# Two cross-attention layers, each followed by a mixture-of-experts feed-forward block

A Trainium2 kernel in raw Bass, and a series of changes to it. Each change is traced through the code, then its result is given.

One list, `schedule`, is built in Python, and the PE, ACT, DVE and Pool each walk it in order, emitting their own part of every item; SP issues most loads and most of the final stores. With these inputs B is 8, C is 128, SK is 120, INNER is 1024, E is 8, HID0 is 256 and HID1 is 512, so the first attention runs in `STEPS` = 32 steps. `plan` gives every PSUM result a bank and a fill number, and `bank_full` and `bank_read` order its producer, its reader and the next fill of that bank. Many F32 operands are split into `_hi` and `_lo` parts and multiplied as three products. SBUF is allocated as a stack: tensors made with `sb1` are released when their block closes, and tensors allocated afterwards take the same bytes, so program order and semaphores must keep old readers ahead of new writers.

## The inputs

The reference program's inputs, by name, type and shape:

~~~text
x: float32 [8, 128, 128]
ctx_1024: float32 [8, 120, 128]
g_xattn: float32 [2]
g_ffn: float32 [2]
L0_xattn_ln_gamma: float32 [128]
L0_xattn_ln_beta: float32 [128]
L0_xattn_w_q: float32 [128, 1024]
L0_xattn_w_kv: float32 [128, 2048]
L0_xattn_w_out: float32 [1024, 128]
L0_xattn_b_out: float32 [128]
L0_xattn_gate: float32 [1]
L0_ffn_gate_w: float32 [128, 8]
L0_ffn_gate_b: float32 [8]
L0_ffn_w1: float32 [8, 128, 256]
L0_ffn_b1: float32 [8, 256]
L0_ffn_w2: float32 [8, 256, 128]
L0_ffn_b2: float32 [8, 128]
L1_xattn_Wq: float32 [128, 128]
L1_xattn_bq: float32 [128]
L1_xattn_Wk: float32 [128, 128]
L1_xattn_bk: float32 [128]
L1_xattn_Wv: float32 [128, 128]
L1_xattn_bv: float32 [128]
L1_ffn_Wr1: float32 [128, 32]
L1_ffn_br1: float32 [32]
L1_ffn_Wr2: float32 [32, 8]
L1_ffn_br2: float32 [8]
L1_ffn_Ws1: float32 [128, 512]
L1_ffn_bs1: float32 [512]
L1_ffn_Ws2: float32 [512, 128]
L1_ffn_bs2: float32 [128]
L1_ffn_We1: float32 [8, 128, 512]
L1_ffn_be1: float32 [8, 512]
L1_ffn_We2: float32 [8, 512, 128]
L1_ffn_be2: float32 [8, 128]
~~~

## The kernel

This version passes the check below. Parts that the changes do not touch are left out, as marked.

~~~python
import concourse.bass as bass
from concourse import mybir
from contextlib import ExitStack
F32 = mybir.dt.float32
F32R = mybir.dt.float32r
BF16 = mybir.dt.bfloat16
I32 = mybir.dt.int32
U32 = mybir.dt.uint32
ALU = mybir.AluOpType
ACT = mybir.ActivationFunctionType
AX = mybir.AxisListType.X
BANKS = 8
EPS = 1e-5
def flamingo_kernel(nc: bass.Bass, t, out: bass.AP):
    B, TOK, C = t["x"].shape
    SK = t["ctx_1024"].shape[1]
    INNER = t["L0_xattn_w_q"].shape[1]
    DH = 64
    H = INNER // DH
    CH = INNER // 128
    N = B * TOK
    HALF = N // 2
    HB = B // 2
    KHALF = HB * SK
    SCALE0 = float(DH) ** -0.5
    SCALE1 = float(C) ** -0.5
    E = t["L0_ffn_w1"].shape[0]
    HID0 = t["L0_ffn_w1"].shape[2]
    HC0 = HID0 // 128
    HID1 = t["L1_ffn_We1"].shape[2]
    HC1 = HID1 // 128
    R1 = t["L1_ffn_Wr1"].shape[1]
    HG = 4
    GROUPS = H // HG
    STEPS = B * GROUPS
    TILES = 2 * HALF // 128 + E - 1
    TG = 4
    TGROUPS = -(-TILES // TG)
    SLOTS = TILES * 128
    PAGES = HALF // 128
    RING = 3
    CW = C + 2
    FREE = 1 + 2 * HALF
    def group_tiles(g):
        return range(TG * g, min(TG * (g + 1), TILES))
    LT, LPV, LY = 3, 4, 7
    X0, X0N = "x", "x normed"
    schedule = []
    def expert_units(p):
        return [(1, p, e) for e in range(E)]
    def route_items(n, p):
        return [("logits", n, p), ("top", n, p), ("hot", n, p), ("weights", n, p), ("wT", n, p), ("b2", n, p)]
    def tile_items(lag=2):
        for j in range(TILES + lag):
            if j < TILES:
                if j % TG == TG - 2 and j // TG + 1 < TGROUPS:
                    schedule.append(("gT", j // TG + 1))
                schedule.append(("upt", j))
            if j >= lag:
                schedule.append(("dnt", j - lag))
    def norm_items(n, p):
        return [("stats", n, p), ("xhat", n, p), ("xT", n, p)]
    AHEAD = 7
    ahead_of_tiles = [(3, 0, E)] + [(3, 0, e) for e in range(AHEAD)]
    behind_tiles = [(3, 1, E)] + [(3, 0, e) for e in range(AHEAD, E)]
    units = expert_units(0) + expert_units(1) + ahead_of_tiles + behind_tiles
    unit_at = {unit: u for u, unit in enumerate(units)}
    chunks_of = {1: HC0, 3: HC1}
    def add_units(mine, between):
        rest = list(between)
        def some():
            if rest:
                schedule.extend(rest.pop(0))
        for n, p, e in mine:
            u = unit_at[(n, p, e)]
            schedule.extend(("up", n, p, e, c) for c in range(chunks_of[n]))
            some()
            if u:
                schedule.append(("down", *units[u - 1]))
            some()
        return rest
    def parts_of(unit):
        return [("part", *unit, i) for i in range(HB)]
    def add_second_units(mine, between, last, into_last):
        rest = list(between)
        summed = []
        def some():
            if rest:
                schedule.extend(rest.pop(0))
        for unit in mine:
            schedule.extend(("up", *unit, c) for c in range(0, HC1 // 2))
            if last is not None and last[0] == 1:
                schedule.append(("down", *last))
                last = None
            schedule.extend(summed)
            some()
            schedule.extend(("up", *unit, c) for c in range(HC1 // 2, HC1))
            some()
            if last is not None:
                schedule.extend(parts_of(last)[0:HB // 2])
                some()
                schedule.extend(parts_of(last)[HB // 2:])
                some()
                summed = [("down", *last)]
            last = unit
        schedule.extend(parts_of(last)[0:HB // 2])
        schedule.extend(summed)
        schedule.extend(into_last)
        schedule.extend(parts_of(last)[HB // 2:])
        schedule.append(("down", *last))
        return rest
    def one_by_one(items):
        return [[item] for item in items]
    schedule += [("ctxT", 0), ("split", "w_v", 0), ("split", "w_v", 1), ("ctxT", 1)]
    schedule += [("v0", 0, 0), ("v0", 0, 1), ("stats", X0, 0), ("v0", 1, 0), ("v0", 1, 1)]
    schedule += [("split", "w_k", 0), ("xhat", X0, 0), ("stats", X0, 1), ("v0", 2, 0), ("v0", 2, 1)]
    schedule += [("stats", X0N, 0), ("split", "w_k", 1), ("xhat", X0, 1), ("v0", 3, 0), ("v0", 3, 1)]
    schedule += [("cols",), ("xhat", X0N, 0), ("stats", X0N, 1), ("v0", 4, 0), ("v0", 4, 1)]
    schedule += [("split", "w_q", 0), ("xhat", X0N, 1), ("split", "w_q", 1)]
    schedule += [("v0", b, p) for b in range(5, B) for p in range(2)]
    for c in range(CH):
        schedule += [("k0", c, p) for p in range(2)]
        schedule += {3: [("xT", 0, 0)], 4: [("xT", 0, 1)], 7: [("xbias", 0)]}.get(c, [])
    schedule += [("q0", c, 0) for c in range(CH)]
    for c in range(CH):
        schedule += [("attend", c), ("q0", c, 1)]
        if c >= 4 and c % 2 == 0:
            schedule.append(("split", "w1", (c - 4) // 2))
    first_done = HB * GROUPS - 1 + LY + 1
    early = first_done - 5
    ahead = {early: ("stats", 1, (0, HB // 2)), early + 1: ("xhat", 1, (0, HB // 2))}
    spaced = dict(zip((0, 1, 4, 7, 8, 9, 10, 12), [("stats", 1, (HB // 2, HB)), ("xhat", 1, (HB // 2, HB)),
                                                   ("xT", 1, 0), *route_items(1, 0)[:-1]]))
    tail = expert_units(0)[:3]
    for i in range(CH, STEPS + LY):
        schedule.append(("attend", i))
        if 4 <= i < 4 + 2 * E and i % 2 == 0:
            schedule.append(("split", "w1", (i - 4) // 2))
        if i in ahead:
            schedule.append(ahead[i])
        if i - first_done in spaced:
            schedule.append(spaced[i - first_done])
        if i in (STEPS, STEPS + 2, STEPS + 4):
            add_units([tail.pop(0)], [])
    n_tail = 3 - len(tail)
    def with_gaps(items, after):
        return [part for item in items for part in ([[item], []] if item[0] in after else [[item]])]
    attend1 = {p: with_gaps(norm_items(2, p) + [("q1", p), ("s1", p), ("s1exp", p), ("pT1", p), ("o1", p)], ("xhat",))
               for p in range(2)}
    into_ff1 = [[("stats", 3, 0)], [("xhat", 3, 0)], [], [], [("xT", 3, 0)], [("r1", 0)],
                [("xbias", 3, 0), ("logits", 3, 0), ("lexp", 3, 0)]]
    splits = [("split", "we1", i) for i in range(E + 1)]
    rest = add_units(expert_units(0)[n_tail:], [[("stats", 1, 1), ("b2", 1, 0)]] + one_by_one(
        [("xhat", 1, 1), ("k1", 0), ("xT", 1, 1), ("logits", 1, 1), ("top", 1, 1), ("v1", 0),
         ("hot", 1, 1), ("weights", 1, 1), ("k1", 1), ("v1", 1), ("wT", 1, 1), ("b2", 1, 1)]))
    chain = [[]] + attend1[0] + into_ff1
    chain = [(rest[k] if k < len(rest) else []) + items for k, items in enumerate(chain)]
    chain = [splits[k:k + 1] + items for k, items in enumerate(chain)]
    chain[0] = [("consts",)] + chain[0]
    rest = add_units(expert_units(1), chain)
# ... lines 161 to 174 left out
    schedule.insert(-1, ("comb",))
    def by_scalar(item):
        return item[0] == "v0" or item[2] == 1 or (item[0] == "q0" and item[1] % 2 == 1)
    def part_key(item):
        _, n, p, e, i = item
        return ("down2" if (n, p, e) == units[-1] and i >= HB // 2 else "down", n, p, e)
    fill_at = {}
    fills_of_bank = [0] * BANKS
    def plan(key, bank):
        fill_at[key] = (bank, fills_of_bank[bank])
        fills_of_bank[bank] += 1
    FILLS = ("ctxT", "cols", "v0", "k0", "xT", "q0", "logits", "wT", "b2", "k1", "v1", "q1", "s1", "pT1", "o1",
             "r1", "up", "rank", "bias", "gT", "upt")
    S0_BANKS = (0, 1, 5, 7)
    turn = downs = 0
    step = -1
    for item in schedule:
        if item[0] in FILLS and 0 <= step < STEPS + LY - 1:
            spare = (4, 6) if item[0] == "q0" else (0, 1) if item[0] == "up" else (6,)
            plan(item, spare[turn % len(spare)])
            turn += 1
        elif item[0] in FILLS:
            plan(item, turn % 6)
            turn += 1
        elif item[0] == "dnt" or (item[0] == "down" and item[1] == 1):
            plan(item, 6 + downs % 2)
            downs += 1
        elif item[0] == "part" and (item[4] == 0 or item[1:] == (*units[-1], HB // 2)):
            plan(part_key(item), 6 + downs % 2)
            downs += 1
        elif item[0] == "attend":
            i = step = item[1]
            if i < STEPS and i % 2 == 0:
                plan(("s0", i), S0_BANKS[i % 4])
                plan(("s0", i + 1), S0_BANKS[i % 4 + 1])
            if 0 <= i - LT < STEPS:
                plan(("pT0", i - LT), 2 + i % 2)
            if 0 <= i - LPV < STEPS and (i - LPV) % 2:
                plan(("o0", i - LPV), 4)
            if 0 <= i - LY < STEPS and (i - LY) % GROUPS == GROUPS - 1:
                plan(("y0", (i - LY) // GROUPS), 6)
    with ExitStack() as ctx:
        def sb(name, shape, dt=F32):
            return ctx.enter_context(nc.sbuf_tensor(f"{name}_sb", shape, dt))
        def sem(name):
            return ctx.enter_context(nc.semaphore(name))
        bank = [ctx.enter_context(nc.psum_tensor(f"bank{i}", [128, 512], F32)) for i in range(BANKS)]
        bank_full = [sem(f"bank_full{i}") for i in range(BANKS)]
        bank_read = [sem(f"bank_read{i}") for i in range(BANKS)]
        def ps(key):
            return bank[fill_at[key][0]]
        def full(key):
            return bank_full[fill_at[key][0]]
        def read(key):
            return bank_read[fill_at[key][0]]
        def wait_full(eng, key):
            b, n = fill_at[key]
            eng.wait_ge(bank_full[b], n + 1)
        def wait_read(eng, key):
            b, n = fill_at[key]
            eng.wait_ge(bank_read[b], n + 1)
        def open_bank(eng, key):
            b, n = fill_at[key]
            if n:
                eng.wait_ge(bank_read[b], n)
            return bank[b]
        x = sb("x", [128, B, C])
        ctx_tok = sb("ctx_tok", [SK, B, C])
        ctxT = sb("ctxT", [C, B * SK])
        xnT_hi, xnT_lo = sb("xnT_hi", [C, N], F32R), sb("xnT_lo", [C, N], F32R)
        xhat_wide = sb("xhat", [128, B, CW])
        xhat = xhat_wide[:, :, 0:C]
        xnT = sb("xnT", [C, N])
        w_q = sb("w_q", [C, INNER])
        w_kv = sb("w_kv", [C, 2 * INNER])
        w_out = sb("w_out", [128, CH, C])
        w1 = sb("w1", [C, E, HID0])
        w2 = sb("w2", [128, E, HC0, C])
        with ExitStack() as turn1:
            def sb1(name, shape, dt=F32):
                return turn1.enter_context(nc.sbuf_tensor(f"{name}_sb", shape, dt))
            w_q_hi, w_q_lo = sb1("w_q_hi", [C, INNER], F32R), sb1("w_q_lo", [C, INNER], F32R)
        we2 = sb("we2", [128, E + 1, HC1, C])
        wqkv1 = sb("wqkv1", [C, 3, C])
        gate_w = sb("gate_w", [C, E])
        wr1 = sb("wr1", [C, R1])
        wr2 = sb("wr2", [R1, E])
        b2_0 = sb("b2_0", [E, C])
        b2_1 = sb("b2_1", [E, C])
        ROW_B1, ROW_BE1, ROW_BS1 = 0, E * HC0, E * HC0 + E * HC1
        ROW_G = ROW_BS1 + HC1
        ROWS = ROW_G + 5
        col_rows_all = sb("col_rows", [128, CW])
        col_rows, zero_rows = col_rows_all[0:ROWS, 0:128], col_rows_all[64:128]
        cols = sb("cols", [128, ROWS])
        GAMMA, BETA, BQ, BK, BR1 = range(ROW_G, ROW_G + 5)
        b_out_row = sb("b_out_row", [128, C])
        bv_row = sb("bv_row", [SK, C])
        bs2_row = sb("bs2_row", [128, C])
        gate_b_row = sb("gate_b_row", [128, E])
        br2_row = sb("br2_row", [128, E])
# ... lines 276 to 279 left out
        iota_e = sb("iota_e", [128, E])
        minus_half = sb("minus_half", [128, B])
        stats = sb("stats", [128, B, 6])
        mv = sb("mv", [128, B, 2])
        veps = sb("veps", [128, B])
        rstd = sb("rstd", [128, B])
        logits = sb("logits", [128, B, E])
        probs = sb("probs", [128, B, E])
        small = sb("small", [128, B])
        small2 = sb("small2", [128, B])
        psum1 = sb("psum1", [128, B])
        top = sb("top", [128, B, 8])
        top_at = sb("top_at", [128, B, 8], U32)
        top_atf = sb("top_atf", [128, B, 8])
        topw = sb("topw", [128, B, 2])
        wts = sb("wts", [128, B, E])
        wtsT = ctx_tok[0:E, :, :].rearrange("p b c -> p (b c)")
        with ExitStack() as turn1:
            ctxT_hi, ctxT_lo = sb1("ctxT_hi", [C, B * SK], F32R), sb1("ctxT_lo", [C, B * SK], F32R)
        with ExitStack() as turn1:
            w1_hi, w1_lo = sb1("w1_hi", [C, E, HID0], F32R), sb1("w1_lo", [C, E, HID0], F32R)
        w1_after = sb("w1_after", [C, 2 * E * HID0])
        hot = sb("hot", [128, 2, B, E])
        hotw = sb("hotw", [128, 2, HB, E])
        pT0_all = sb("pT0", [128, 2, HG, 128])
        pT0_own = pT0_all[0:SK]
        p0_ring = sb("p0", [128, 4, HG, SK])
        negmax = sb("negmax", [128, 2, HG])
        sum0 = sb("sum0", [128, 2, HG])
        recip0 = sb("recip0", [128, 2, HG])
        p0 = [p0_ring[:, (i + 2) % 4] for i in range(4)]
        with ExitStack() as turn1:
            w_v_hi, w_v_lo = sb1("w_v_hi", [C, INNER], F32R), sb1("w_v_lo", [C, INNER], F32R)
            w_k_hi, w_k_lo = sb1("w_k_hi", [C, INNER], F32R), sb1("w_k_lo", [C, INNER], F32R)
        with ExitStack() as turn1:
            qT = sb1("qT", [128, CH, N])
            kT = sb1("kT", [128, CH, B * SK])
            v0 = sb1("v0", [SK, B, H, DH])
        we1 = sb("we1", [C, E + 1, HID1])
        we1_hi, we1_lo = sb("we1_hi", [C, E + 1, HID1], F32R), sb("we1_lo", [C, E + 1, HID1], F32R)
        be1 = sb("be1", [E, HID1])
        before_m = sb("before_m", [128, 128], BF16)
        ones_m = sb("ones_m", [128, 128], BF16)
        lower_e = sb("lower_e", [128, E, E])
        iota_j = sb("iota_j", [128, TILES])
        iota_p = sb("iota_p", [128, 1])
        filled = sb("filled", [128, PAGES])
        sel = sb("sel", [128, HB + 1, E], BF16)
        more = sb("more", [128, E, PAGES])
        tiles_of = sb("tiles_of", [128, E])
        lowers = sb("lowers", [128, E, E])
        start_of = sb("start_of", [128, E])
        slot_of = sb("slot_of", [128, HB, E])
        slot_k = sb("slot_k", [128, 2, HB, E])
        slot_f = sb("slot_f", [128, 2, HB])
        slots = sb("slots", [128, 2, HB], I32)
        targets = sb("targets", [128, TILES], I32)
        target_f = sb("target_f", [128, TILES])
        second = sb("second", [128, TILES])
        pad_f = sb("pad_f", [128, TILES])
        free_row = sb("free_row", [128, TILES])
        skipped = sb("skipped", [128, E])
        page_of = sb("page_of", [128, TILES], I32)
        page_f = sb("page_f", [128, TILES])
        past = sb("past", [128, TILES, E])
        tile_ef = sb("tile_ef", [128, TILES])
        tile_e = sb("tile_e", [128, TILES], I32)
        tile_hot = sb("tile_hot", [E, TILES])
        bias_t = sb("bias_t", [128, HC1, TILES])
        comb_w = sb("comb_w", [128, HB, 2])
        hT = sb("hT", [128, 2, HC1, HALF])
        q1T = sb("q1T", [C, N])
        k1T = sb("k1T", [C, B * SK])
        v1 = sb("v1", [SK, B, C])
        r1T = sb("r1T", [R1, N])
        p1 = p0_ring[:].rearrange("p r h k -> p (r h) k")[:, 0:B, :]
        pT1 = w_out[0:SK]
        oT = w_kv[:, :].rearrange("p (r c q) -> p r c q", r=2, q=128)
        def w1_tile(j):
            per = E * HID0 // HID1
            if j < per:
                return w1[:].rearrange("p e h -> p (e h)")[:, HID1 * j:HID1 * (j + 1)]
            if j < 2 * per:
                return w2[:].rearrange("p e k c -> p (e k c)")[:, HID1 * (j - per):HID1 * (j - per + 1)]
            return w1_after[:, HID1 * (j - 2 * per):HID1 * (j - 2 * per + 1)]
        x_rows_wide = w_kv[:, 0:TILES * CW].rearrange("p (j c) -> p j c", c=CW)
        x_rows = x_rows_wide[:, :, 0:C]
        y_of = w_q[:, :].rearrange("p (k b c) -> p k b c", k=2, c=C)
        xsT = pT0_all[:].rearrange("p r h q -> p r (h q)")
        hT_t = p0_ring[:].rearrange("p r h k -> p (r h k)")[:, 0:RING * HC1 * 128] \
            .rearrange("p (r c q) -> p r c q", r=RING, q=128)
        xs_hbm = nc.dram_tensor("xs_hbm", (E * HALF + 128, CW), F32).ap()
        ys_hbm = nc.dram_tensor("ys_hbm", (FREE + SLOTS, C), F32).ap()
# ... lines 373 to 375 left out
        parts = {
            "w_v": (w_kv[:, INNER:], w_v_hi[:], w_v_lo[:]),
            "w_k": (w_kv[:, 0:INNER], w_k_hi[:], w_k_lo[:]),
            "w_q": (w_q[:], w_q_hi[:], w_q_lo[:]),
            "w1": tuple(w[:].rearrange("p e h -> p (e h)") for w in (w1, w1_hi, w1_lo)),
            "we1": tuple(w[:].rearrange("p e h -> p (e h)") for w in (we1, we1_hi, we1_lo)),
        }
        loaded = {}
        for name in ("ctx_0", "ctx_1", "x", "w_v", "w_k", "w_q", "w_out", "cols", "w1", "w2", "we1", "we2", "wqkv1",
                     "router", "rows", "b_out", "gates", "be1", "xs_clear"):
            loaded[name] = sem(f"loaded_{name}")
# ... lines 387 to 423 left out
        def split_cols(name, i):
            width = HID0 if name == "w1" else 512
            return slice(width * i, width * (i + 1))
        def half_of(p):
            if isinstance(p, tuple):
                return slice(*p)
            return slice(HB * p, HB * (p + 1))
        def bcast_rows(src, rows):
            return src.rearrange("(a n) -> a n", a=1).partition_broadcast(rows)
        block = ctx.enter_context(nc.Block())
        LOAD_COUNT = {"cols": 8, "rows": 4, "gates": 3, "router": 5, "wqkv1": 3, "we1": 2, "we2": 2}
        def wait_loaded(eng, name):
            eng.wait_ge(loaded[name], 16 * LOAD_COUNT.get(name, 1))
        row = lambda v: v.rearrange("(a n) -> a n", a=1)
        @block.sync
        def _(sp):
            def load(dst, src, name):
                sp.dma_start(dst, src).then_inc(loaded[name], 16)
            load(ctx_tok[:, 0:HB], t["ctx_1024"][0:HB].rearrange("b s c -> s b c"), "ctx_0")
            load(w_kv[:, INNER:], t["L0_xattn_w_kv"][:, INNER:], "w_v")
            load(ctx_tok[:, HB:B], t["ctx_1024"][HB:B].rearrange("b s c -> s b c"), "ctx_1")
            load(x[:], t["x"].rearrange("b s c -> s b c"), "x")
            load(w_kv[:, 0:INNER], t["L0_xattn_w_kv"][:, 0:INNER], "w_k")
            load(w_q[:], t["L0_xattn_w_q"], "w_q")
            sp.wait_ge(zeroed, 1)
            load(col_rows[ROW_B1:ROW_BE1, :], t["L0_ffn_b1"].rearrange("e (k p) -> (e k) p", p=128), "cols")
            load(col_rows[ROW_BE1:ROW_BS1, :], t["L1_ffn_be1"].rearrange("e (k p) -> (e k) p", p=128), "cols")
            load(col_rows[ROW_BS1:ROW_G, :], t["L1_ffn_bs1"].rearrange("(k p) -> k p", p=128), "cols")
            load(col_rows[GAMMA:GAMMA + 1, :], row(t["L0_xattn_ln_gamma"]), "cols")
            load(col_rows[BETA:BETA + 1, :], row(t["L0_xattn_ln_beta"]), "cols")
            load(col_rows[BQ:BQ + 1, :], row(t["L1_xattn_bq"]), "cols")
            load(col_rows[BK:BK + 1, :], row(t["L1_xattn_bk"]), "cols")
            load(col_rows[BR1:BR1 + 1, 0:R1], row(t["L1_ffn_br1"]), "cols")
            load(gates[:, 0:2], bcast_rows(t["g_xattn"], 128), "gates")
            load(gates[:, 2:4], bcast_rows(t["g_ffn"], 128), "gates")
            load(gates[:, 4:5], bcast_rows(t["L0_xattn_gate"], 128), "gates")
            load(b_out_row[:], bcast_rows(t["L0_xattn_b_out"], 128), "b_out")
            load(w_out[:], t["L0_xattn_w_out"].rearrange("(k p) c -> p k c", p=128), "w_out")
            load(w1[:], t["L0_ffn_w1"].rearrange("e c h -> c e h"), "w1")
            load(w2[:], t["L0_ffn_w2"].rearrange("e (k p) c -> p e k c", p=128), "w2")
            wait_full(sp, ("q0", CH - 1, 1))
            load(we2[:, 0:E], t["L1_ffn_We2"].rearrange("e (k p) c -> p e k c", p=128), "we2")
            load(we2[:, E], t["L1_ffn_Ws2"].rearrange("(k p) c -> p k c", p=128), "we2")
            load(xs_hbm.rearrange("(j s) c -> s j c", s=64),
                 zero_rows.unsqueeze(1).broadcast_to([64, E * HALF // 64 + 2, CW]), "xs_clear")
            wait_full(sp, ("s0", STEPS - 1))
            wait_full(sp, ("o0", STEPS - 1))
            load(we1[:, 0, :], t["L1_ffn_Ws1"], "we1")
            load(we1[:, 1:], t["L1_ffn_We1"].rearrange("e c h -> c e h"), "we1")
            load(be1[:], t["L1_ffn_be1"], "be1")
            e_regs = [ctx.enter_context(sp.register(f"w1_of_tile{j}")) for j in range(TILES)]
            page_regs = [ctx.enter_context(sp.register(f"page_of_tile{j}")) for j in range(TILES)]
            sp.wait_ge(tile_e_ready, 1)
            sp.reg_load(e_regs, tile_e[0:1, :])
            sp.reg_load(page_regs, page_of[0:1, :])
            wait_read(sp, ("down", 1, 1, E - 1))
            def load_w1(js):
                for j in js:
                    e = sp.snap(e_regs[j], min_val=0, max_val=E - 1)
                    sp.dma_start(w1_tile(j), t["L1_ffn_We1"][bass.ds(e, 1), :, :].rearrange("a c h -> (a c) h")) \
                        .then_inc(w1_landed[j], 16)
            load_w1(range(0, TG))
            sp.wait_ge(scattered, 16 * 2 * HB)
            pages = xs_hbm.rearrange("(j s) c -> j s c", s=128)
            for g in range(TGROUPS):
                for j in group_tiles(g):
                    page = sp.snap(page_regs[j], min_val=0, max_val=E * PAGES)
                    sp.dma_start(x_rows_wide[:, j, :], pages[bass.ds(page, 1), :, :].rearrange("a s c -> (a s) c")) \
                        .then_inc(xs_landed[j], 16)
                load_w1(range(TG * (g + 1), min(TG * (g + 2), TILES)))
            sp.wait_ge(returned, 16 * TILES)
            for i in range(HB):
                for k in range(2):
                    at = HALF * k + 1 + 128 * i
                    sp.dma_start(y_of[:, k, i, :], ys_hbm[at:at + 128, :]).then_inc(gathered[i], 16)
            for i, b in enumerate([*range(HB, B), *range(0, HB, 2)]):
                sp.wait_ge(x_ready, i + 1 if b >= HB else HB + b + 1)
                sp.dma_start(out[b], x[:, b, :]).then_inc(stored, 16)
            sp.wait_ge(stored, 16 * B)
        @block.gpsimd
        def _(pool):
# ... lines 505 to 513 left out
            def load(dst, src, name):
                pool.dma_start(dst, src).then_inc(loaded[name], 16)
# ... lines 516 to 530 left out
            for item in schedule:
                if item[0] == "split":
                    splits += 1
                    if item[1] != "w_v":
# ... lines 535 to 537 left out
                        nc.gpsimd.tensor_tensor(lo[:, at], raw[:, at], hi[:, at].bitcast(F32), ALU.subtract) \
                            .then_inc(lo_ready_pool, 1)
                    if item == ("split", "w_q", 1):
                        for load_args in late[:4]:
                            load(*load_args)
                elif item[0] == "attend" and 0 <= item[1] - 1 < STEPS:
                    j = item[1] - 1
                    pool.wait_ge(recip_ready, j + 1)
                    nc.gpsimd.tensor_tensor(p0[j % 4], p0[j % 4], recip0[:, j % 2, :].unsqueeze(2)
                                            .broadcast_to([128, HG, SK]), ALU.mult).then_inc(probs_ready, 1)
                    if 8 <= j < len(late) + 4:
                        load(*late[j - 4])
                elif item[0] == "consts":
                    wait_full(pool, ("s0", STEPS - 1))
                    wait_full(pool, ("o0", STEPS - 1))
                    nc.gpsimd.memset(ones_m[:], 1.0).then_inc(pool_chain, 1)
                    nc.gpsimd.memset(lowers[:], 1.0).then_inc(pool_chain, 1)
# ... lines 555 to 571 left out
                elif item[0] == "scatter":
                    i = item[1]
                    if i == 0:
                        pool.wait_ge(slots_ready, 1)
                        pool.wait_ge(loaded["xs_clear"], 16)
                    else:
                        pool.wait_ge(scattered, 16 * 2 * i)
                    for k in range(2):
# ... lines 580 to 599 left out
        def _(act):
            def copy_out(key, dst, src):
                wait_full(act, key)
                nc.scalar.copy(dst, src).then_inc(read(key), 1)
            shifted = biases1 = 0
            gates_done = False
            for item in schedule:
                kind = item[0]
                if kind == "split":
                    name, i = item[1:]
                    raw, hi, lo = parts[name]
                    at = split_cols(name, i)
                    wait_loaded(act, name)
                    nc.scalar.copy(hi[:, at], raw[:, at]).then_inc(hi_ready, 1)
                elif kind == "v0":
                    _, b, p = item
                    copy_out(item, v0[:, b, H // 2 * p:H // 2 * (p + 1), 0:DH],
                             ps(item)[0:SK, :].rearrange("p (h d) -> p h d", d=DH))
                elif kind == "k0" and item[2] == 1:
# ... lines 619 to 622 left out
                    copy_out(item, kT[:, item[1], KHALF:2 * KHALF], ps(item)[:, 0:KHALF])
                elif kind == "q0" and by_scalar(item):
                    _, c, p = item
                    wait_full(act, item)
                    nc.scalar.mul(qT[:, c, HALF * p:HALF * (p + 1)], ps(item)[:, :], SCALE0).then_inc(read(item), 1)
                elif kind == "attend":
                    i = item[1]
                    j = i - LT
                    if 0 <= j < STEPS:
                        if j >= 4:
                            wait_full(act, ("o0", (j - 4) | 1))
                        copy_out(("pT0", j), pT0[j % 4],
                                 ps(("pT0", j))[0:SK, :].rearrange("p (h q) -> p h q", h=HG))
                    j = i - LPV
                    if 0 <= j < STEPS and j % 2:
                        b, half = j // GROUPS, (j % GROUPS) // 2
                        if b >= 2:
                            wait_full(act, ("y0", b - 2))
                        copy_out(("o0", j), oT[:, b % 2, half * CH // 2:(half + 1) * CH // 2, :],
                                 ps(("o0", j))[:, :].rearrange("p (c q) -> p c q", q=128))
                    if i < STEPS and i % 2 == 0:
                        wait_read(act, ("s0", i))
                        nc.scalar.activation(p0[i % 4], p0[i % 4], ACT.Exp) \
                            .then_inc(exps0_ready, 1)
                    elif i < STEPS:
                        act.wait_ge(bias0_ready, i // 2 + 1)
                        if i >= 4:
# ... lines 650 to 664 left out
                elif kind == "s1exp":
# ... lines 666 to 669 left out
                    for i, b in enumerate(range(HB * p, HB * (p + 1))):
                        nc.scalar.activation(p1[:, b, :], ps(key)[:, SK * i:SK * (i + 1)], ACT.Exp,
                                             bias=small[:, b:b + 1], accum_out=psum1[:, b:b + 1]) \
                            .then_inc(read(key) if i == HB - 1 else probs1_ready, 1)
                elif kind == "up":
                    _, n, p, e, c = item
# ... lines 676 to 700 left out
        def _(dve):
            chain = [0]
            def link(ins):
                chain[0] += 1
                ins.then_inc(dve_chain, 1)
                dve.wait_ge(dve_chain, chain[0])
            def copy_out(key, dst, src):
                wait_full(dve, key)
                nc.vector.tensor_copy(dst, src).then_inc(read(key), 1)
            def split_two(raw, hi, lo, signal):
                link(nc.vector.tensor_copy(hi, raw))
                nc.vector.tensor_tensor(lo, raw, hi.bitcast(F32), ALU.subtract).then_inc(signal, 1)
            def attend(i):
                if i < STEPS:
                    key = ("s0", i)
# ... lines 716 to 1031 left out
        def _(pe):
            def attend(i):
                if i < STEPS and i % 2 == 0:
                    b, g = i // GROUPS, i % GROUPS
                    dst = [open_bank(pe, ("s0", i)), open_bank(pe, ("s0", i + 1))]
                    for j in range(HG):
                        c = (g // 2) * HG + j
                        if b % HB == 0:
                            wait_read(pe, ("q0", c, b // HB))
                            wait_read(pe, ("k0", c, b // HB))
                        for odd in range(2):
# ... lines 1043 to 1057 left out
                if 0 <= m < STEPS and m % 2:
# ... lines 1059 to 1063 left out
                    if half == 0:
                        wait_read(pe, ("v0", b, 0))
                        wait_read(pe, ("v0", b, 1))
                    for j in range(HG):
                        for odd in range(2):
# ... lines 1069 to 1086 left out
            def first(name):
                if name not in seen:
                    seen.add(name)
                    wait_loaded(pe, name)
            def product(dst, lhsT, rhs, cols_l, cols_r):
                (lh, ll), (rh, rl) = lhsT, rhs
                nc.tensor.matmul(dst, lh[:, cols_l], rl[:, cols_r], start=True, stop=False)
                nc.tensor.matmul(dst, lh[:, cols_l], rh[:, cols_r], start=False, stop=False)
                return nc.tensor.matmul(dst, ll[:, cols_l], rh[:, cols_r], start=False, stop=True)
# ... lines 1096 to 1101 left out
            for item in schedule:
# ... lines 1103 to 1109 left out
                if kind == "part":
                    _, n, p, e, i = item
                    key = part_key(item)
                    if i == 0 or (i == HB // 2 and key[0] == "down2"):
                        open_bank(pe, key)
                        first("we2")
                        for c in range(HC1):
                            wait_read(pe, ("up", n, p, e, c))
                    for c in range(HC1):
                        last = nc.tensor.matmul(ps(key)[:, C * i:C * (i + 1)],
# ... lines 1120 to 1166 left out
                elif kind == "logits":
                    _, n, p = item
                    first("router")
                    wait_read(pe, ("xT", n, p) if n == 1 else ("r1", p))
                    src, w = (xnT, gate_w) if n == 1 else (r1T, wr2)
                    for i in range(HB):
# ... lines 1173 to 1285 left out
                elif kind == "down":
# ... lines 1287 to 1289 left out
                    for c in range(chunks):
                        wait_read(pe, ("up", n, p, e, c))
                    slot = unit_at[(n, p, e)] % 2
                    for i in range(HB):
# ... lines 1294 to 1297 left out
_OUT = ((8, 128, 128), "float32")
def kernel(**inputs):
# ... lines 1300 to 1305 left out
    for name, value in inputs.items():
        a = _np.ascontiguousarray(value)
        arrays[f"in_{name}"] = a
        tensors[name] = nc.dram_tensor(f"in_{name}", a.shape, _mybir.dt.from_np(a.dtype),
                                       kind="ExternalInput").ap()
    out = nc.dram_tensor("out_0", _OUT[0], _mybir.dt.from_np(_np.dtype(_OUT[1])), kind="ExternalOutput").ap()
# ... lines 1312 to 1315 left out
~~~

## The check

Each version is built for the chip and then run in the instruction-level simulator with its race detector on. The run must end, and the outputs must be finite and agree with the reference within bounds. A version can fail by a data race (a PSUM bank conflict among them), a semaphore race, a deadlock, NaN or inf, wrong values, a read of memory that it has not written, or a refusal by the build. The simulator fills memory that was never written with NaN and refuses most reads of bytes that still belong to an earlier tile.

## Change 1, to the kernel above

~~~diff
--- before.py
+++ after.py
@@ -117,7 +117,7 @@
     schedule += [("stats", X0N, 0), ("split", "w_k", 1), ("xhat", X0, 1), ("v0", 3, 0), ("v0", 3, 1)]
     schedule += [("cols",), ("xhat", X0N, 0), ("stats", X0N, 1), ("v0", 4, 0), ("v0", 4, 1)]
     schedule += [("split", "w_q", 0), ("xhat", X0N, 1), ("split", "w_q", 1)]
-    schedule += [("v0", b, p) for b in range(5, B) for p in range(2)]
+    late_values = [("v0", b, p) for b in range(5, B) for p in range(2)]
     for c in range(CH):
         schedule += [("k0", c, p) for p in range(2)]
         schedule += {3: [("xT", 0, 0)], 4: [("xT", 0, 1)], 7: [("xbias", 0)]}.get(c, [])
@@ -134,6 +134,8 @@
     tail = expert_units(0)[:3]
     for i in range(CH, STEPS + LY):
         schedule.append(("attend", i))
+        if i >= 14 and i % 2 == 0 and late_values:
+            schedule.append(late_values.pop(0))
         if 4 <= i < 4 + 2 * E and i % 2 == 0:
             schedule.append(("split", "w1", (i - 4) // 2))
         if i in ahead:
@@ -190,7 +192,7 @@
     step = -1
     for item in schedule:
         if item[0] in FILLS and 0 <= step < STEPS + LY - 1:
-            spare = (4, 6) if item[0] == "q0" else (0, 1) if item[0] == "up" else (6,)
+            spare = (4, 6) if item[0] in ("q0", "v0") else (0, 1) if item[0] == "up" else (6,)
             plan(item, spare[turn % len(spare)])
             turn += 1
         elif item[0] in FILLS:
@@ -249,11 +251,14 @@
         w_kv = sb("w_kv", [C, 2 * INNER])
         w_out = sb("w_out", [128, CH, C])
         w1 = sb("w1", [C, E, HID0])
-        w2 = sb("w2", [128, E, HC0, C])
         with ExitStack() as turn1:
             def sb1(name, shape, dt=F32):
                 return turn1.enter_context(nc.sbuf_tensor(f"{name}_sb", shape, dt))
+            ctxT_hi, ctxT_lo = sb1("ctxT_hi", [C, B * SK], F32R), sb1("ctxT_lo", [C, B * SK], F32R)
+        w2 = sb("w2", [128, E, HC0, C])
+        with ExitStack() as turn1:
             w_q_hi, w_q_lo = sb1("w_q_hi", [C, INNER], F32R), sb1("w_q_lo", [C, INNER], F32R)
+            w_v_hi, w_v_lo = sb1("w_v_hi", [C, INNER], F32R), sb1("w_v_lo", [C, INNER], F32R)
         we2 = sb("we2", [128, E + 1, HC1, C])
         wqkv1 = sb("wqkv1", [C, 3, C])
         gate_w = sb("gate_w", [C, E])
@@ -295,8 +300,6 @@
         wts = sb("wts", [128, B, E])
         wtsT = ctx_tok[0:E, :, :].rearrange("p b c -> p (b c)")
         with ExitStack() as turn1:
-            ctxT_hi, ctxT_lo = sb1("ctxT_hi", [C, B * SK], F32R), sb1("ctxT_lo", [C, B * SK], F32R)
-        with ExitStack() as turn1:
             w1_hi, w1_lo = sb1("w1_hi", [C, E, HID0], F32R), sb1("w1_lo", [C, E, HID0], F32R)
         w1_after = sb("w1_after", [C, 2 * E * HID0])
         hot = sb("hot", [128, 2, B, E])
@@ -309,7 +312,6 @@
         recip0 = sb("recip0", [128, 2, HG])
         p0 = [p0_ring[:, (i + 2) % 4] for i in range(4)]
         with ExitStack() as turn1:
-            w_v_hi, w_v_lo = sb1("w_v_hi", [C, INNER], F32R), sb1("w_v_lo", [C, INNER], F32R)
             w_k_hi, w_k_lo = sb1("w_k_hi", [C, INNER], F32R), sb1("w_k_lo", [C, INNER], F32R)
         with ExitStack() as turn1:
             qT = sb1("qT", [128, CH, N])
@@ -460,8 +462,9 @@
             load(b_out_row[:], bcast_rows(t["L0_xattn_b_out"], 128), "b_out")
             load(w_out[:], t["L0_xattn_w_out"].rearrange("(k p) c -> p k c", p=128), "w_out")
             load(w1[:], t["L0_ffn_w1"].rearrange("e c h -> c e h"), "w1")
+            wait_full(sp, ("q0", CH - 1, 1))
+            wait_full(sp, ("v0", B - 1, 1))
             load(w2[:], t["L0_ffn_w2"].rearrange("e (k p) c -> p e k c", p=128), "w2")
-            wait_full(sp, ("q0", CH - 1, 1))
             load(we2[:, 0:E], t["L1_ffn_We2"].rearrange("e (k p) c -> p e k c", p=128), "we2")
             load(we2[:, E], t["L1_ffn_Ws2"].rearrange("(k p) c -> p k c", p=128), "we2")
             load(xs_hbm.rearrange("(j s) c -> s j c", s=64),
~~~

The change puts the last six `v0` items on even steps 14 to 24, places `ctxT_hi`/`ctxT_lo` under `w2` and `w_v_hi`/`w_v_lo` under `we2`, and waits before loading `w2`. Two things are to be checked: whether the `w2` and `we2` loads follow the last reads of the tensors beneath them, and whether each late `v0` on banks 4 and 6 is copied out before its `o0` needs it.

`ctxT_hi` and `ctxT_lo` take 1920 words under `w2`'s 2048. `w_q_hi` through `w_v_lo` take 4096 under `we2`'s 4608. The last `q0` product is at step 7 and the last `v0` product, `("v0", 7, 1)`, at step 24. SP waits for both products' fills of bank 4 before it issues `w2`, then `we2`. Matmuls complete in program order, as the Trainium skill ("TensorE: Matmul & The Clock Gate") states, so the second wait covers every earlier matmul's reads. Both loads follow the last reads beneath them.

Forty-seven fills precede the late items, so `turn % 2` gives them banks 6, 4, 6, 4, 6, 4. `o0` takes bank 4 at odd steps. `("v0", 5, 1)`, at step 16, opens bank 4 after ACT has copied `o0` 11 in step 15. `o0` 13, at step 17, opens it after ACT's `v0` copy, which ACT emits right after step 16. The other two bank-4 items repeat this at steps 20 and 24.

With `LPV` = 4, `o0` first needs batches 5, 6 and 7 at steps 25, 29 and 33. Their second halves are issued at 16, 20 and 24, and `wait_read` on both halves holds the PE until the copies are done.

Verdict: it passes the check.

Result: the version passed the check.

## Change 2, on top of change 1

~~~diff
--- before.py
+++ after.py
@@ -134,7 +134,7 @@
     tail = expert_units(0)[:3]
     for i in range(CH, STEPS + LY):
         schedule.append(("attend", i))
-        if i >= 14 and i % 2 == 0 and late_values:
+        if late_values:
             schedule.append(late_values.pop(0))
         if 4 <= i < 4 + 2 * E and i % 2 == 0:
             schedule.append(("split", "w1", (i - 4) // 2))
@@ -462,9 +462,9 @@
             load(b_out_row[:], bcast_rows(t["L0_xattn_b_out"], 128), "b_out")
             load(w_out[:], t["L0_xattn_w_out"].rearrange("(k p) c -> p k c", p=128), "w_out")
             load(w1[:], t["L0_ffn_w1"].rearrange("e c h -> c e h"), "w1")
+            load(w2[:], t["L0_ffn_w2"].rearrange("e (k p) c -> p e k c", p=128), "w2")
             wait_full(sp, ("q0", CH - 1, 1))
             wait_full(sp, ("v0", B - 1, 1))
-            load(w2[:], t["L0_ffn_w2"].rearrange("e (k p) c -> p e k c", p=128), "w2")
             load(we2[:, 0:E], t["L1_ffn_We2"].rearrange("e (k p) c -> p e k c", p=128), "we2")
             load(we2[:, E], t["L1_ffn_Ws2"].rearrange("(k p) c -> p k c", p=128), "we2")
             load(xs_hbm.rearrange("(j s) c -> s j c", s=64),
~~~

The change issues the late `v0` items one per step from step 8 and moves the `w2` load ahead of the waits on `q0` and `v0`. Two things are to be checked: whether late `v0` fills of banks 4 and 6 keep their planned order with `o0` and `y0`, and whether the `w2` load starts only after the last matmul that reads `ctxT_hi`/`ctxT_lo`.

`plan` numbers fills in `schedule` order, and the PE walks the same list. Forty-seven fills come first, so the six late `v0` items take banks 6, 4, 6, 4, 6, 4 at steps 8 to 13. At each step `attend` is planned before `v0`: `o0` takes bank 4 at steps 9, 11 and 13, and `y0` takes bank 6 at step 10. `open_bank` makes each fill wait until all earlier fills of its bank are read, so the order holds.

`w2` has 2048 words and covers all 1920 words of `ctxT_hi` and `ctxT_lo`. Ahead of its load SP now executes one wait only, `sp.wait_ge(zeroed, 1)`, which guards the `col_rows` loads. Those feed `("cols",)`, which stands before every `k0` and late `v0`, so `zeroed` cannot report their reads.

Both `wait_full` lines now stand behind the load. Nothing orders it after the DVE subtraction that reads `ctxT_hi` to form `ctxT_lo`, nor after the products up to `("v0", 7, 1)` at step 13. The write to `w2` races with these reads of `ctxT_hi`, and on a chip it could replace the context operand.

Verdict: it fails with a data race.

Result: the version failed with a data race.

~~~text
RaceCondition: Single-core race (core 0)
WRITE(w2_sb) without proper synchronization with prior op READ(ctxT_hi_sb) which is DVE instruction #3, but this WRITE is only synchronized with DVE instructions through #0. The current op is SDMA packets on HWDGE queue of SP (qSPDynamicHW) engines 0,1,2,3,4,5,6,7,8,9,10,11,12,13,14,15 (#20 on engine 0).
Prior Instruction I-1332 : DVE TensorTensor wait:S[dve_chain]>=1 out=[dt.float32r@ctxT_lo_sb_set:[[960, 128], [1, 480]]] in=[dt.float32@ctxT_sb_set:[[960, 128], [1, 480]], dt.float32@ctxT_hi_sb_set:[[960, 128], [1, 480]]] op=AluOpType.subtract  update:S[ctx_split]++1
[cut]
~~~

## Change 3, on top of change 1

~~~diff
--- before.py
+++ after.py
@@ -134,7 +134,7 @@
     tail = expert_units(0)[:3]
     for i in range(CH, STEPS + LY):
         schedule.append(("attend", i))
-        if i >= 14 and i % 2 == 0 and late_values:
+        if late_values:
             schedule.append(late_values.pop(0))
         if 4 <= i < 4 + 2 * E and i % 2 == 0:
             schedule.append(("split", "w1", (i - 4) // 2))
@@ -251,12 +251,10 @@
         w_kv = sb("w_kv", [C, 2 * INNER])
         w_out = sb("w_out", [128, CH, C])
         w1 = sb("w1", [C, E, HID0])
+        w2 = sb("w2", [128, E, HC0, C])
         with ExitStack() as turn1:
             def sb1(name, shape, dt=F32):
                 return turn1.enter_context(nc.sbuf_tensor(f"{name}_sb", shape, dt))
-            ctxT_hi, ctxT_lo = sb1("ctxT_hi", [C, B * SK], F32R), sb1("ctxT_lo", [C, B * SK], F32R)
-        w2 = sb("w2", [128, E, HC0, C])
-        with ExitStack() as turn1:
             w_q_hi, w_q_lo = sb1("w_q_hi", [C, INNER], F32R), sb1("w_q_lo", [C, INNER], F32R)
             w_v_hi, w_v_lo = sb1("w_v_hi", [C, INNER], F32R), sb1("w_v_lo", [C, INNER], F32R)
         we2 = sb("we2", [128, E + 1, HC1, C])
@@ -299,6 +297,8 @@
         topw = sb("topw", [128, B, 2])
         wts = sb("wts", [128, B, E])
         wtsT = ctx_tok[0:E, :, :].rearrange("p b c -> p (b c)")
+        with ExitStack() as turn1:
+            ctxT_hi, ctxT_lo = sb1("ctxT_hi", [C, B * SK], F32R), sb1("ctxT_lo", [C, B * SK], F32R)
         with ExitStack() as turn1:
             w1_hi, w1_lo = sb1("w1_hi", [C, E, HID0], F32R), sb1("w1_lo", [C, E, HID0], F32R)
         w1_after = sb("w1_after", [C, 2 * E * HID0])
~~~

The change issues the late `v0` items one per step from step 8 and moves `ctxT_hi`/`ctxT_lo` from under `w2` to under `w1_hi`/`w1_lo`. Two things are to be checked: whether each `w1` split writes only bytes of `ctxT_hi`/`ctxT_lo` that no later `v0` matmul reads, and whether the `we2` load follows the last read of `w_v_hi`/`w_v_lo`.

`ctxT_hi` takes words 0 to 959 of the shared block and `ctxT_lo` 960 to 1919; `w1_hi` then takes 0 to 2047. Split e writes `w1_hi` words 256e to 256e + 255. Splits 0 and 1, at steps 4 and 6, end at word 511. Batch 5 reads `ctxT_hi` columns 600 to 719, so `("v0", 5, 0)` at step 8 is still clean.

Step 8 goes on with split 2, which writes words 512 to 767, over those columns. `("v0", 5, 1)` comes at step 9. Forty-seven fills precede the late items, so the first takes bank 6 and this one bank 4, just behind `o0` 5. `open_bank` therefore holds it until ACT has copied `o0` 5 in its step 9, after its copy for split 2. The Trainium skill ("PSUM — Partial Sum Buffer") calls ScalarE's queue strict FIFO, so split 2 has written by then. The product reads `ctxT_hi` from bytes that `w1_hi` owns; a chip would use rounded `w1` weights as context.

`w_v_hi`/`w_v_lo` are last read by `("v0", 7, 1)` at step 13, and `wait_full(sp, ("v0", B - 1, 1))` precedes the `we2` load, so that place holds.

Verdict: it reads memory that it has not written, or goes out of bounds.

Result: the version read memory that it had not written, or went out of bounds.

~~~text
RuntimeError: Attempt to read data for sbuf tensor ctxT_hi_sb (id: 56) accessed memory that's potentially conflicting with
  - w1_hi_sb (line 257, 
~~~
